# A change to a kernel

A Trainium2 kernel in raw Bass. Each change is traced through the code before it is run; then its result is given, and at the end why.

## The inputs

The reference program's inputs, by name, type and shape:

~~~text
x: float32 [4, 1024, 256]
ctx_768: float32 [4, 77, 192]
L0_xattn_Wq: float32 [256, 512]
L0_xattn_Wk: float32 [192, 512]
L0_xattn_Wv: float32 [192, 512]
L0_xattn_Wo: float32 [512, 256]
L0_xattn_bo: float32 [256]
L0_ffn_gate_w: float32 [256, 8]
L0_ffn_w1: float32 [8, 256, 1024]
L0_ffn_b1: float32 [8, 1024]
L0_ffn_w2: float32 [8, 1024, 256]
L0_ffn_b2: float32 [8, 256]
L1_xattn_Wq: float32 [256, 1024]
L1_xattn_Wk: float32 [192, 1024]
L1_xattn_Wv: float32 [192, 1024]
L1_xattn_Wo: float32 [1024, 256]
L1_xattn_bo: float32 [256]
L1_ffn_Wg: float32 [256, 16]
L1_ffn_bg: float32 [16]
L1_ffn_w1: float32 [16, 256, 256]
L1_ffn_b1: float32 [16, 1]
L1_ffn_w2: float32 [16, 256, 256]
L1_ffn_b2: float32 [16, 1]
L1_ffn_w3: float32 [16, 256, 256]
L1_ffn_b3: float32 [16, 1]
~~~

## The kernel

This version passes the check below. Parts that the changes do not touch are left out, as marked.

~~~python
import math
from contextlib import ExitStack
import concourse.bass as bass
from concourse import mybir
F32 = mybir.dt.float32
F32R = mybir.dt.float32r
U32 = mybir.dt.uint32
ALU = mybir.AluOpType
ACT = mybir.ActivationFunctionType
AX_X = mybir.AxisListType.X
P = 128
B, S, D = 4, 1024, 256
# ... lines 13 to 15 left out
DH = 64
KC = DC // DH
# ... lines 18 to 30 left out
E1, K1 = 16, 64
ROUNDS1, JOBS1, SLOTS1, FETCHED1 = K1 // 8, 2 * E1, 8, 10
# ... lines 33 to 40 left out
GELU_CR0, Y_CR0, READ_CR0 = NCK * FT + 2, 4, 2 * TPC
STAGE = max(WC0, HEADS[1] * D)
EPS = 1e-5
LOWEST = -3.0e38
class Program:
    def __init__(self, nc, ctx):
        self.nc, self.ctx = nc, ctx
        self.banks = ctx.enter_context(nc.psum_tensor("banks", [P, 8, 512], F32))
        self.bank = [self.banks[:, i, :] for i in range(8)]
        self.x = self.sb("x_res", [P, B * NT, D])
        self.mean = self.sb("mean", [P, B * NT])
        self.rstd = self.sb("rstd", [P, B * NT])
        self.shift = self.sb("shift", [P, B * NT])
        self.ident = self.sb("ident", [P, P])
        self.route_w = self.sb("route_w", [P, B, TOPK0])
        self.route_i = self.sb("route_i", [P, B, 8], U32)
        R = 2 * E1
        with ExitStack() as over:
            self.ffn_bias = self.sb("ffn_bias", [P, B, D], F32, over)
        with ExitStack() as over:
            self.wide, self.upper = self.sb("f1.wide", [P, 4, P], F32, over), self.sb("f1.upper_s", [P, 4, R], F32, over)
            self.e_arg, self.e_val = (self.sb(f"f1.{nm}", [P, 3, R], F32, over) for nm in ("e_arg", "e_val"))
            self.z_half = self.sb("f1.z_half", [P, 2, R], F32, over)
            self.pick, self.diff, self.diff_picked = (self.sb(f"f1.{nm}", [P, R], F32, over) for nm in ("pick", "diff", "diff_picked"))
        self.sb("ffn_bias_place", [P, B, D])
        with ExitStack() as over:
            self.stage = self.sb("stage", [P, STAGE], F32, over)
        with ExitStack() as over:
            self.xg = self.sb("f1.xg", [P, FETCHED1, D], F32, over)
            self.acts = self.sb("f1.acts", [P, 3, 2, KD * P], F32, over)
        self.sb("stage_place", [P, STAGE])
        self.w_hi, self.w_lo = [], []
        with ExitStack() as over:
            for j in range(TOPK0):
                self.w_hi.append(self.sb(f"f0.w_hi{j}", [P, WC0], F32R, over))
                self.w_lo.append(self.sb(f"f0.w_lo{j}", [P, WC0], F32R, over))
        self.gv = []
        with ExitStack() as over:
            for n in range(2):
                self.gv.append([self.sb(f"{nm}{n}", [P, *shape], F32R, over)
                                for nm, shape in (("g_hi", (KD, GW)), ("g_lo", (KD, GW)), ("v_hi", (NCH, D)), ("v_lo", (NCH, D)))])
                if n == 0:
                    self.sb("between", [P, 2 * WC0 - 2 * KD * GW - 2 * NCH * D], F32, over)
            self.w_next = self.sb("w_next", [P, 2, KC, HEADS[1] // 4 * P], F32, over)
        with ExitStack() as over:
            self.sb("until_w_next", [P, 2 * WC0 + 2 * KD * GW + 2 * NCH * D], F32, over)
            self.row0 = self.sb("f0.row0", [1, D], F32, over)
            self.meanT0 = self.sb("f0.meanT0", [P, KD, P], F32, over)
        with ExitStack() as over:
            self.sb("until_w1", [P, 2 * WC0 - 5 * WC1], F32, over)
            self.w1 = self.sb("f1.w", [P, SLOTS1, WC1], F32, over)
            self.sb("after_w1", [P, 2 * KD * GW + 2 * NCH * D - 3 * WC1], F32, over)
            self.xn_rows = self.sb("f1.xn", [P, NT, D], F32, over)
            self.lg = self.sb("f1.lg", [P, B // 2, CHK], F32, over)
        self.sb("weights", [P, 4 * WC0])
        with ExitStack() as over:
            self.xT_hi, self.xT_lo = self.sb("xT_hi", [P, KD, S], F32R, over), self.sb("xT_lo", [P, KD, S], F32R, over)
        with ExitStack() as over:
            self.w1_x = self.sb("f1.w_x", [P, 2, WC1], F32, over)
        self.sb("xT_place", [P, 2 * KD * S])
        pairs = [heads // 2 for heads in HEADS]
        with ExitStack() as over:
            kv0 = [self.sb(f"{nm}0", [P, pairs[0], B * NC], F32, over) for nm in ("kT", "vT")]
        with ExitStack() as over:
            self.xT_pair = self.sb("f1.xT", [P, 2, KD * 2 * P], F32, over)
            self.left = self.sb("f1.left", [P, CHK], F32, over)
            self.ex1 = self.sb("f1.ex", [P, CHK], F32, over)
# ... lines 108 to 113 stand in the diff
            kv1 = [self.sb(f"{nm}1", [P, pairs[1], B * NC], F32, over) for nm in ("kT", "vT")]
        with ExitStack() as over:
            self.w1_kv = self.sb("f1.w_kv", [P, 3, WC1], F32, over)
        self.sb("kv1_place", [P, 2 * pairs[1] * B * NC])
        self.kT, self.vT = zip(kv0, kv1)
        self.wg = self.sb("choice_wg", [P, KD, 3 * E1])
        self.bg = self.sb("choice_bg", [P, 1])
        self.first_row = self.sb("choice_first_row", [P, B // 2])
        self.bias = self.sb("choice_bias", [P, 3, E1])
        self.const_in, self.bias_in = self.sem("f1_const_in"), self.sem("f1_bias_in")
        self.weights_in = [self.sem(f"weights_in{n}") for n in range(2)]
        self.carry = self.sb("wait_carry", [P, 224])
        self.carries = 0
        self.one = self.sb("one", [P, 1])
    def wait_apart(self, engine, sem, value):
        engine.wait_ge(sem, value)
        spare = self.carry[:, self.carries:self.carries + 1]
        if engine is self.nc.vector:
            ins = engine.memset(spare, 0.0)
        else:
            ins = engine.tensor_tensor(spare, self.one[:], self.one[:], ALU.mult)
        self.carries += 1
        return ins
    def load_choice_constants(self, sp, wg_in, bg_in, first_row_in, b1_in, b2_in, b3_in):
        sp.dma_start(self.wg[:], wg_in.rearrange("(c p) e -> p c e", p=P)).then_inc(self.const_in, 16)
        sp.dma_start(self.bg[:], bg_in).then_inc(self.const_in, 16)
        sp.dma_start(self.first_row[:], first_row_in).then_inc(self.const_in, 16)
        for n, bi in enumerate((b1_in, b2_in, b3_in)):
            sp.dma_start(self.bias[:, n, :], bi.to_broadcast([P, E1])).then_inc(self.bias_in, 16)
    def query_weights(self, layer):
        pairs = HEADS[layer] // 2
        return (self.stage[:, 0:pairs * D].rearrange("p (c n) -> p c n", c=pairs),
                self.stage[:, STAGE // 2:STAGE // 2 + pairs * D].rearrange("p (c n) -> p c n", c=pairs))
    def sb(self, name, shape, dt=F32, ctx=None):
        ctx = ctx or self.ctx
        tile = ctx.enter_context(self.nc.sbuf_tensor(name, shape, dt))
        if -(-math.prod(shape[1:]) // HALF_LINE) % 2:
            ctx.enter_context(self.nc.sbuf_tensor(f"{name}.rest", [P, HALF_LINE], F32))
        return tile
    def sem(self, name):
        return self.ctx.enter_context(self.nc.semaphore(name))
class Front:
    def __init__(self, pr, gate_in, iota_in, w1_in, b1_in, w2_in, b2_in):
        self.pr = pr
        self.gate_in, self.iota_in, self.w1_in, self.b1_in, self.w2_in, self.b2_in = gate_in, iota_in, w1_in, b1_in, w2_in, b2_in
        def sb(nm, shape, dt=F32):
            return pr.sb(f"f0.{nm}", shape, dt)
        def sem(nm):
            return pr.sem(f"f0_{nm}")
        self.b1 = sb("b1", [P, JOBS0, FT])
        self.gate = sb("gate", [P, KD, E0])
        self.b2 = sb("b2", [E0, D])
        self.iota = sb("iota", [P, E0])
        self.mr = sb("mean_rstd", [P, B * NT])
        self.mr_sum = sb("mean_rstd_sum", [P, B])
        self.minus = sb("minus_ones", [P, D])
        self.ones_row = sb("ones_row", [1, P])
        self.ones = sb("ones", [P, 1])
        self.lg = sb("logits", [P, B, E0])
        self.top = sb("top", [P, B, 8])
        self.topi = sb("topi", [P, B, 8])
        self.best = sb("best", [P, B, 8])
        self.ez = sb("ez", [P, B, E0])
        self.tot = sb("tot", [P, B])
        self.rtot = sb("rtot", [P, B])
        self.probs = sb("probs", [P, B, E0])
# ... lines 180 to 231 left out
    def mean_rstd(self, dve, lo, hi):
# ... lines 233 to 235 left out
        dve.tensor_reduce(self.mr_sum[:, lo:hi], self.mr[:, cols].rearrange("p (b t) -> p b t", t=NT), AX_X,
                          ALU.add).then_inc(self.const_set, 1)
    def route_pe(self, pe, n, stage, lo, hi, half_of, sums, row, meanT, logits):
        if stage == 0:
            pe.wait_ge(self.const_set, 4 + n)
            for b in range(lo, hi):
                for k, (weight, rows) in enumerate(sums(b)):
                    pe.matmul(half_of(b)[0:1, :], weight, rows, start=(k == 0), stop=False)
# ... lines 244 to 282 left out
    def route_dve(self, dve, n, stage, lo, hi):
# ... lines 284 to 298 left out
        if stage == 2:
            dve.wait_ge(self.exp_done, n + 1)
            self.then(dve, dve.tensor_reduce(self.tot[:, part], ez[:, part, :], AX_X, ALU.add))
# ... lines 302 to 308 left out
            self.then(dve, dve.tensor_tensor(self.pair[:, part], top[:, part, 0], top[:, part, 1], ALU.add))
# ... lines 310 to 312 left out
        if stage == 3:
# ... lines 314 to 318 left out
            for b in range(lo, hi):
                dve.tensor_tensor(self.comb[:, b, :], hit[:, b, 0, :], hit[:, b, 1, :], ALU.add).then_inc(self.comb_done, 1)
class Choice:
    ROWS = 2 * E1
# ... lines 323 to 325 left out
    def __init__(self, pr):
        self.pr = pr
        def sem(nm):
            return pr.sem(f"f1_{nm}")
# ... lines 330 to 334 left out
        self.args_done, self.rows_made, self.weights_made = sem("args_done"), sem("rows_made"), sem("weights_made")
# ... lines 336 to 341 left out
        pr, cols = self.pr, bass.ts(b, NT)
# ... lines 343 to 350 left out
        pr, t = self.pr, self.TILES[n]
# ... lines 352 to 358 left out
        pr, t = self.pr, self.TILES[n]
# ... lines 360 to 378 left out
    def logits(self, pe, b, g, bank):
# ... lines 380 to 382 left out
        cols = slice(0, 2 * E1) if b % 2 else slice(E1, 3 * E1)
# ... lines 384 to 387 left out
                               skip_group_check=True)
        mm.then_inc(self.logits_done, 1)
    def take(self, dve, b, g, bank):
        lg, new = self.pr.lg[0:self.ALL, b // 2, bass.ts(g, 2 * P)], bank[0:self.ALL, bass.ts(g, 2 * P)]
        dve.wait_ge(self.logits_done, 2 * b + g + 1)
        if b % 2:
            dve.wait_ge(self.lg_taken, 2 * (b - 1) + g + 1)
            ins = dve.tensor_tensor(lg, lg, new, ALU.add)
        else:
            ins = dve.tensor_scalar(lg, new, self.pr.bg[0:self.ALL, 0:1], None, ALU.add)
        ins.then_inc(self.lg_taken, 1)
    def round(self, dve, q, r):
        n, cols = self.ALL, bass.ts(r, 8)
        left = self.pr.left[0:n, :]
        now = left if r else self.pr.lg[0:n, q, :]
        if r == 0:
            dve.wait_ge(self.lg_taken, 4 * q + 4)
            if q:
                dve.wait_ge(self.wide_turned, q)
        dve.max(self.pr.vals[0:n, cols], now).then_inc(self.vals_done, 1)
        dve.wait_ge(self.vals_done, q * ROUNDS1 + r + 1)
        if r == 0:
            dve.tensor_scalar(self.pr.nmax[0:n, :], self.pr.vals[0:n, 0:1], -1.0, None, ALU.mult).then_inc(self.nmax_done, 1)
        ins = dve.max_index(self.pr.idx[0:n, cols], self.pr.vals[0:n, cols], now)
        if r < ROUNDS1 - 1:
            ins = dve.match_replace(left, self.pr.vals[0:n, cols], now, LOWEST)
        self.then(dve, ins)
    def sums(self, act, q):
        n, pr = self.ALL, self.pr
        act.wait_ge(self.nmax_done, q + 1)
        act.activation(pr.ex1[0:n, :], pr.lg[0:n, q, :], ACT.Exp, bias=self.pr.nmax[0:n, :],
                       accum_out=self.pr.tot[0:n, :]).then_inc(self.exp_done, 1)
        if q:
            act.wait_ge(self.wide_turned, q)
        act.activation(self.pr.wide[0:n, 2, :], self.pr.nmax[0:n, :].to_broadcast([n, P]), ACT.Copy).then_inc(self.wide_act, 1)
        act.wait_ge(self.exp_done, 2 * q + 1)
        act.activation(self.pr.wide[0:n, 3, :], self.pr.tot[0:n, :].to_broadcast([n, P]), ACT.Copy).then_inc(self.wide_act, 1)
    def of_rows(self, half):
        return slice(self.ROWS * half, self.ROWS * (half + 1)), slice(None, None, -1) if half else slice(None)
    def widen_values(self, act, q):
        act.wait_ge(self.vals_done, ROUNDS1 * (q + 1))
        for half in range(2):
            at, way = self.of_rows(half)
            act.activation(self.pr.wide[at, 1, :].rearrange("p (a k) -> p a k", a=2),
                           self.pr.vals[at, way].unsqueeze(1).to_broadcast([self.ROWS, 2, K1]), ACT.Copy).then_inc(self.wide_act, 1)
    def widen_rows(self, dve, q):
        for half in range(2):
            at, way = self.of_rows(half)
            dve.tensor_scalar(self.pr.wide[at, 0, :].rearrange("p (a k) -> p a k", a=2),
                              self.pr.idx[at, way].unsqueeze(1).to_broadcast([self.ROWS, 2, K1]), self.pr.first_row[at, q:q + 1], None,
                              ALU.add).then_inc(self.wide_idx, 1)
    def turn_wide(self, pe, q, bank):
        n = self.ALL
        pe.wait_ge(self.wide_act, 4 * q + 4)
        pe.wait_ge(self.wide_idx, 2 * q + 2)
        for v in range(4):
            mm = pe.transpose(bank[:, bass.ts(v, n)], self.pr.wide[0:n, v, :], self.pr.ident[0:n, 0:n])
        mm.then_inc(self.wide_turned, 1)
    def choose(self, dve, q, bank):
        n, R = self.ALL, self.ROWS
        dve.wait_ge(self.wide_turned, q + 1)
        self.then(dve, dve.tensor_copy(self.pr.upper[:], bank[:, 0:4 * n].rearrange("p (v h c) -> p v h c", v=4, h=2)[:, :, 1, :]))
        l_row, l_val, l_nmax = (bank[:, n * v:n * v + R] for v in range(3))
        u_row, u_val, u_nmax = (self.pr.upper[:, v, :] for v in range(3))
        dve.tensor_tensor(self.pr.pick[:], l_val, u_val, ALU.is_ge)
        self.then(dve, dve.tensor_tensor(self.pr.diff[:], l_row, u_row, ALU.subtract))
        self.then(dve, dve.tensor_tensor(self.pr.diff_picked[:], self.pr.diff[:], self.pr.pick[:], ALU.mult))
# ... lines 455 to 460 stand in the diff
        dve.tensor_tensor(self.pr.e_arg[:, 1, :], self.pr.nmax_all[:], l_nmax, ALU.subtract).then_inc(self.args_done, 1)
        dve.tensor_tensor(self.pr.e_arg[:, 2, :], self.pr.nmax_all[:], u_nmax, ALU.subtract).then_inc(self.args_done, 1)
    def exponentials(self, act, q):
        act.wait_ge(self.args_done, 3 * q + 3)
        act.activation(self.pr.e_val[:], self.pr.e_arg[:], ACT.Exp).then_inc(self.exp_done, 1)
    def weigh(self, dve, q, bank):
        n, R = self.ALL, self.ROWS
        dve.wait_ge(self.exp_done, 2 * q + 2)
        for half, part in enumerate((bank[:, 3 * n:3 * n + R], self.pr.upper[:, 3, :])):
            ins = dve.tensor_tensor(self.pr.z_half[:, half, :], part, self.pr.e_val[:, 1 + half, :], ALU.mult)
        self.then(dve, ins)
        self.then(dve, dve.tensor_tensor(self.pr.z[:], self.pr.z_half[:, 0, :], self.pr.z_half[:, 1, :], ALU.add))
        self.then(dve, dve.reciprocal(self.pr.rz[:], self.pr.z[:]))
        for half in range(2):
            at, own = slice(K1 * half, K1 * half + K1), bass.ts(half, E1)
            dve.tensor_tensor(self.pr.gatew1[at, q, :], self.pr.e_val[at, 0, own], self.pr.rz[at, own], ALU.mult).then_inc(self.weights_made, 1)
def attention_phase(pr, block, name, heads, kT, vT, bo_in, load=None, front=None, after=None, choice_constants=None,
                    choice=None, fetch_first=None):
    nc = pr.nc
    groups = heads // GH
    pairs = heads // 2
    PASSES = B * groups
    UNITS = PASSES * NT
    AHEAD = 2
    LAG_T, LAG_AV, LAG_RES, LAG_ST, LAG_AG, LAG_FIN = 2, 3, 4, 6, 8, 9
    STEPS = UNITS + LAG_FIN + 1
    EXTRA = TURNED0 if front else 0
    ROUTE_AT, SPLIT_AT = 3 * NT - 1, 3 * NT + 4
    def place(u):
        q, t = divmod(u, NT)
        return q // groups, q % groups, q % 2, t
    def choosing(s):
        b, t = divmod(s - NT * groups - NT, NT * groups)
        return (b, t) if choice and 0 <= b < B - 1 else (None, None)
    NORMALISED_AT = {1: (0, 1), 2: (2, 3), 3: (4,), 4: (5,), 5: (6,), 6: (7,)}
    CHOICE_ROUNDS = (51, 53, 55, 57, 59, 61, 63, 64) if choice else ()
    SUMS_AT, LAST_ROUND_AT, MERGE_AT = (54, 64, 65) if choice else (-1,) * 3
    def prep_due(u):
        return u < UNITS + EXTRA and (u >= UNITS or place(u)[1] == 0)
    def preps_before(u):
        return sum(prep_due(v) for v in range(u))
    def finishes(u):
        return 0 <= u < UNITS and place(u)[1] == groups - 1
    def passes_done(u):
        return (u + 1) // (NT * groups)
    with ExitStack() as ctx:
        def sb(nm, shape, dt=F32):
            return pr.sb(f"{name}.{nm}", shape, dt, ctx)
        def sem(nm):
            return pr.sem(f"{name}_{nm}")
        def reach(engine, semaphore, count):
            if count > 0:
                engine.wait_ge(semaphore, count)
        layer = HEADS.index(heads)
        wqT, wo = pr.query_weights(layer)
        bo = sb("bo", [P, D])
        vtail = sb("vtail", [P, GP, TAILS])
        g_hi, g_lo, v_hi, v_lo = zip(*pr.gv)
        xT_hi, xT_lo = pr.xT_hi, pr.xT_lo
        ER = 3
        ex = sb("ex", [P, ER, GW])
        en = sb("en", [P, 2, PW])
        pT = sb("pT", [P, 2, PW])
        pT_hi = sb("pT_hi", [P, 2, PW], F32R)
        pT_lo = sb("pT_lo", [P, 2, PW], F32R)
        xn = sb("xn", [P, 2, D])
        mx = sb("mx", [P, 2, GH])
# ... lines 528 to 534 left out
        if load:
            own = KC * pairs // 2 * P
            own_w = [ex[:].rearrange("p a j -> p (a j)")[:, bass.ts(n, own)].rearrange("p (c n) -> p c n", c=KC)
# ... lines 538 to 565 left out
        FULL = NCH - 1
# ... lines 567 to 579 left out
        last_of, at = {}, 0
        def numbered(use, banks):
            nonlocal at
            before = max(last_of.get(k, 0) for k in banks)
            at += 1
            for k in banks:
                last_of[k] = at
            return at - 1, use, banks, before
        FIRST_USES = [numbered(use, banks) for use, banks in FIRST]
        uses = []
        for s in range(UNITS + max(EXTRA - AHEAD, 0)):
# ... lines 591 to 596 left out
            uses.append((now, at))
# ... lines 598 to 604 left out
        def setup(pe, banks, q, j):
            b, g = q // groups, q % groups
            if j < KD:
                for r in range(GP):
                    for odd in range(2):
                        rows = slice(DH * odd, DH * odd + DH)
                        mm = pe.matmul(pr.bank[banks[odd]][:, bass.ts(r, NC)], wqT[rows, g * GP + r, bass.ts(j, P)],
                                       kT[rows, g * GP + r, bass.ts(b, NC)], start=True, stop=True)
                return mm
            for c in V_USES[j - KD]:
                bank, at = pr.bank[banks[c % FULL // 2]], bass.ts(c % 2, D)
                if c < FULL:
                    for odd in range(2):
                        rows = slice(DH * odd, DH * odd + DH)
                        mm = pe.matmul(bank[rows, at], vT[rows, g * GP + c, b * NC:b * NC + DH], wo[rows, g * GP + c, :],
                                       start=True, stop=True)
                else:
                    for r in range(GP):
                        mm = pe.matmul(bank[r * TAILS:(r + 1) * TAILS, at], vtail[:, r, :], wo[:, g * GP + r, :],
# ... lines 624 to 660 left out
        def take_mean(dve, b):
# ... lines 662 to 664 left out
            dve.tensor_scalar(bare_ve[:, b, :], bare_mv[:, b, :, 1], EPS, None, ALU.add).then_inc(bare_ve_done, 1)
# ... lines 666 to 707 left out
        def _(pe):
            def project(n, m):
# ... lines 710 to 716 left out
                if n and m:
                    reach(pe, proj_copied, 2 * (OWN + m - 1))
                elif not n:
                    reach(pe, proj_copied, 2 * (m - 2))
                for c in range(KC):
                    for odd in range(2):
                        rows = slice(DH * odd, DH * odd + DH)
                        mm = pe.matmul(pr.bank[proj_banks(n, m)[odd]][:, 0:B * NC], w[rows, c, bass.ts(pp, P)], cT[rows, c, :],
# ... lines 725 to 730 left out
            def misc(n, use, banks, before):
# ... lines 732 to 735 left out
                reach(pe, misc_free, before)
# ... lines 737 to 741 left out
            def scores(u):
                _, _, p, t = place(u)
                reach(pe, sub_done, u - 1)
                reach(pe, tail_copied, u - 2)
# ... lines 746 to 754 left out
            def probs_transpose(u):
                pe.wait_ge(mul_done, u + 1)
                pe.wait_ge(sub_done, min(u + 2, UNITS))
                reach(pe, pT_copied, u)
# ... lines 759 to 763 left out
            def attend(u):
                p = place(u)[2]
                pe.wait_ge(pT_lo_done, u + 1)
                reach(pe, res_done, u)
# ... lines 768 to 834 left out
        def _(act):
# ... lines 836 to 854 left out
            def probT_copy(u):
                act.wait_ge(tr_done, u + 1)
                reach(act, av_done, u - 1)
# ... lines 858 to 933 left out
        def _(dve):
# ... lines 935 to 949 left out
            def score_sub(u):
                dve.wait_ge(max_done, u + 1)
                reach(dve, mul_done, u + 1 - ER)
# ... lines 953 to 955 left out
            def exp_sum(u):
                dve.wait_ge(exp_done, u + 1)
                dve.tensor_reduce(sm[:, u % 2, :], ex[:, u % ER, 0:GW].rearrange("p (h j) -> p h j", h=GH),
                                  AX_X, ALU.add).then_inc(sum_done, 1)
# ... lines 960 to 962 left out
            def residual(u):
# ... lines 964 to 968 left out
                dve.tensor_tensor(xt, xt, av_bank[:, 0:D], ALU.add).then_inc(res_done, 1)
# ... lines 970 to 978 left out
            def batch_mean(u):
                b, _, p, _ = place(u)
                dve.tensor_copy(pr.mean[:, bass.ts(b, NT)], mv[:, p, :, 0])
                dve.tensor_scalar(ve[:, p, :], mv[:, p, :, 1], EPS, None, ALU.add).then_inc(ve_done, 1)
# ... lines 983 to 1068 left out
        def _(pool):
            def normalise_probs(u):
                pool.wait_ge(rec_done, u + 1)
                reach(pool, tr_done, u - 1)
# ... lines 1073 to 1082 left out
            def add_bo(u):
# ... lines 1084 to 1086 left out
                pool.tensor_tensor(xt, xt, bo[:], ALU.add).then_inc(bo_added, 1)
# ... lines 1088 to 1121 left out
def ffn0_phase(pr, block, fr, att, next_wqT_in, next_wo_in):
# ... lines 1123 to 1132 left out
    with ExitStack() as ctx:
        def sb(nm, shape, dt=F32):
            return pr.sb(f"f0.{nm}", shape, dt, ctx)
        def sem(nm):
            return pr.sem(f"f0_{nm}")
# ... lines 1138 to 1222 left out
        def _(pe):
# ... lines 1224 to 1279 left out
            def body(b, first, last):
                for i in range(HT + LAG if last else HT):
                    if i < HT:
                        hidden(b, i)
                        if first:
                            for n, at in enumerate((COMBT_AT, COMBT2_AT)):
                                if i - at in (0, 1):
                                    weighted_b2(n, i - at)
# ... lines 1288 to 1299 left out
        def _(act):
# ... lines 1301 to 1330 left out
            def body(b, first, last):
                for i in range(HT):
                    gelu(b, i)
                    if first:
                        for n, at in enumerate((COMBT_AT, COMBT2_AT)):
                            if i == at + 1:
# ... lines 1337 to 1345 left out
        def _(dve):
# ... lines 1347 to 1368 left out
            def residual(b, i):
# ... lines 1370 to 1372 left out
                for t in range(TPC):
# ... lines 1374 to 1379 left out
                    dve.scalar_tensor_tensor(out=xt, in0=y_of(i, t), scalar=pr.route_w[:, b + shift, j:j + 1], in1=xt,
                                             op0=ALU.mult, op1=ALU.add).then_inc(y_read, 1)
# ... lines 1382 to 1385 left out
            def batch_stats(b):
# ... lines 1387 to 1392 left out
                dve.tensor_scalar(ve[:], mv[:, :, 1], EPS, None, ALU.add).then_inc(ve_done, 1)
# ... lines 1394 to 1398 left out
            def body(b, first, last):
                for i in range(HT + LAG_RES + 1 if last else HT):
                    if i < HT:
                        split_hidden(b, i)
                        if first:
                            if i == 0:
                                normalise(0, TURNED0)
                            if i == LAG:
                                dve.wait_ge(att["rstd_done"], B)
                                fr.mean_rstd(dve, 1, B)
                            for n, at in enumerate((COMBT_AT, COMBT2_AT)):
                                if i == at:
                                    combT_copy(n)
                            if i == ROUTE_AT + 3:
                                for stage in (0, 1):
                                    fr.route_dve(dve, 1, stage, 1, B)
                            if i - ROUTE_AT - 4 in (0, 1):
                                fr.route_dve(dve, 1, i - ROUTE_AT - 2, 1, B)
                        for t in preps_of_step(i, first, last):
                            if t + 1 < (NT if last else NT + TPC + 1):
                                normalise(b, t + 1)
                            prep_lo(b, t)
                        for piece in split_of_step(i, last):
                            split_lo(b, piece)
                    if (i >= LAG_RES or not first) and (i - LAG_RES) % FT == FT - 1:
                        residual(b, i - LAG_RES)
                    if not first and STATS_AT <= i < AGGR_AT:
                        tile_stats(b - 1, i - STATS_AT)
                    if not first and i == AGGR_AT:
                        batch_stats(b - 1)
            bodies_of(dve, body)
        @block.gpsimd
        def _(pool):
            def add_bias(b, t):
                shift = t // NT
                pr.wait_apart(pool, xn_ready, b * NT + t + 1)
                xt = pr.x[:, b * NT + t, :]
                pool.tensor_tensor(xt, xt, pr.ffn_bias[:, b + shift, :], ALU.add).then_inc(bias_added, 1)
            def rstd(b):
                pr.wait_apart(pool, ve_done, b + 1)
                pool.tensor_tensor(pr.rstd[:, bass.ts(b, NT)], ve[:], power[:], ALU.pow).then_inc(rstd_done, 1)
            pool.memset(power[:], -0.5).then_inc(rstd_done, 1)
            pool.wait_ge(rstd_done, 1)
            pool.wait_ge(att["rstd_done"], B)
            pool.wait_ge(att["res_done"], att["units"])
            for i in range(NT, B * NT):
                b, t = divmod(i, NT)
                n = i - NT
                r = pr.rstd[:, i:i + 1].to_broadcast([P, D])
                to, xt = acc[:, b - 1, t % 2, :], pr.x[:, i, :]
                if t < 2:
                    ins = pool.tensor_tensor(to, xt, r, ALU.mult)
                else:
                    if t >= 4:
                        pool.wait_ge(pool_acc_done, n - 1)
                    pool.tensor_tensor(scaled[:, t % 2, :], xt, r, ALU.mult).then_inc(scaled_done, 1)
                    pool.wait_ge(scaled_done, (b - 1) * (NT - 2) + t - 1)
                    pool.wait_ge(pool_acc_done, n - 1)
                    ins = pool.tensor_tensor(to, to, scaled[:, t % 2, :], ALU.add)
                ins.then_inc(pool_acc_done, 1)
            pool.wait_ge(bias_copied, 1)
            for t in range(TPC):
                add_bias(0, t)
            def body(b, first, last):
                for t in range(TPC, NT):
                    add_bias(b, t)
                if first:
                    pool.wait_ge(bias_copied, 2)
                if not first:
                    rstd(b - 1)
                if not last:
                    for t in range(NT, NT + TPC):
                        add_bias(b, t)
            bodies_of(pool, body)
# ... lines 1473 to 1478 stand in the diff
        self.pr, self.choice, self.xn_dram = pr, choice, xn_dram
        def sem(nm):
            return pr.sem(f"f1_{nm}")
        self.w_in = [sem(f"w_in{n}") for n in range(4)]
        self.xg_in = [sem(f"xg_in{n}") for n in range(FETCHED1)]
        self.in_T, self.in_copied = sem("in_T"), sem("in_copied")
# ... lines 1485 to 1490 stand in the diff
    def number(self, k):
        return sum(q == self.JOBS[k][0] for q, _ in self.JOBS[:k])
    def weights_in(self, n):
        return self.w_in[n % len(self.w_in)], 48 * (n // len(self.w_in) + 1)
    def load_of(self, k):
        q, e = self.JOBS[k]
        return len(self.LOADS) - 1 if q and e == 0 else self.LOADS.index(e)
    def fetch(self, pool, k):
        q, e = self.JOBS[k]
        if self.number(k) == 0:
            pool.wait_ge(self.choice.rows_made, 2 * q + 2)
            pool.wait_ge(self.choice.xn_sent, 32 * (q + 1))
        if k >= FETCHED1:
            pool.wait_ge(self.in_T, k - FETCHED1 + 1)
        pool.indirect_dma_start(self.pr.xg[:, k % FETCHED1, :], None, self.xn_dram[0:(q + 1) * B // 2 * S, :],
                                bass.IndirectOffsetOnAxis(ap=self.pr.rows1[:, q, e:e + 1], axis=0)
                                ).then_inc(self.xg_in[k % FETCHED1], 16)
    def fetch_first(self, pool):
        for k in range(self.EARLY):
            self.fetch(pool, k)
def experts_phase(pr, block, att, choice, ex, y_out, w1_in, w2_in, w3_in):
    nc = pr.nc
    LAST = B - 1
    OUT = ex.OUT
    SUMS_AT, WIDE_AT, EXP_AT = 4, 9, 10
    ROUNDS_BEFORE = {0: (0, 1), 1: (2,), 2: (3, 4), 3: (5,), 4: (6, 7)}
    ADDS = [*range(8), 13, 8, 15, 9, 17, 10, 19, 11, 20, 12, 21, 14, 22, 16, 23, 18, *range(24, JOBS1)]
    FETCHES = [[k] for k in (10, 11, 12)] + [[k, k + 1] for k in range(13, 23, 2)] + [[k] for k in range(23, JOBS1)]
    with ExitStack() as ctx:
        yo = pr.sb("f1.yo", [P, 2, OUT, D], F32, ctx)
        w_last = pr.sb("f1.w_last", [P, 2, WC1], F32, ctx)
        places = [*ex.places, w_last[:, 0, :], w_last[:, 1, :], ex.places[0]]
        xg, acts, bias = pr.xg, pr.acts, pr.bias
        in_bank, h_bank, y_bank = pr.bank[0], [pr.bank[2], pr.bank[3]], [pr.bank[4], pr.bank[5]]
        logits_bank, pair_bank, wide_bank = pr.bank[1], [pr.bank[6], pr.bank[7]], pr.bank[7]
        def reach(engine, semaphore, count):
            if count > 0:
                engine.wait_ge(semaphore, count)
        def act_in(n, k):
            return acts[:, n, k % 2, :]
        @block.sync
        def _(sp):
            def load_weights(first, end):
                for n in range(first, end):
                    e = ex.LOADS[n]
                    done, value = ex.weights_in(n)
                    reach(sp, done, value - 48)
                    for i, w_ap in enumerate((w1_in, w2_in, w3_in)):
                        sp.dma_start(places[e][:, bass.ts(i, KD * D)].rearrange("p (c o) -> p c o", c=KD),
                                     w_ap[e].rearrange("(c p) o -> p c o", p=P)).then_inc(done, 16)
            def send_batch(b):
                sp.wait_ge(choice.xn_done, (b + 1) * NT)
                reach(sp, choice.xn_sent, 16 * b)
                sp.dma_start(ex.xn_dram[b * S:(b + 1) * S, :].rearrange("(t p) d -> p t d", p=P),
                             pr.xn_rows[:]).then_inc(choice.xn_sent, 16)
            def write_batch(b):
                sp.wait_ge(att["res_done"], att["units"] // B * (b + 1))
                reach(sp, choice.x_written, 16 * b)
                sp.dma_start(y_out[b].rearrange("(t p) d -> p t d", p=P),
                             pr.x[:, b * NT:(b + 1) * NT, :]).then_inc(choice.x_written, 16)
            sp.wait_ge(att["res_done"], 1)
            load_weights(0, 2)
            for b in range(2):
                write_batch(b)
                send_batch(b)
            write_batch(2)
            sp.wait_ge(att["res_done"], att["units"] - NT)
# ... lines 1558 to 1566 left out
            sp.wait_ge(ex.y_done, ex.JOBS.index((1, E1 - 1)) + 1)
# ... lines 1568 to 1572 left out
        def _(pe):
            def turn(k):
                pe.wait_ge(ex.xg_in[k % FETCHED1], (k // FETCHED1 + 1) * 16)
                reach(pe, ex.in_copied, k)
# ... lines 1577 to 1582 left out
            def layer(k, n):
# ... lines 1584 to 1586 left out
                reach(pe, ex.relu_done[n], k)
# ... lines 1588 to 1592 left out
            def last_layer(k):
                pe.wait_ge(ex.relu_done[1], k + 1)
                reach(pe, ex.y_ready, k - 1)
# ... lines 1596 to 1602 left out
            for s in range(JOBS1 + 2):
# ... lines 1604 to 1616 left out
                if s + 1 < JOBS1:
                    turn(s + 1)
                if s < JOBS1:
                    layer(s, 0)
                if 1 <= s <= JOBS1:
                    layer(s - 1, 1)
                if s >= 2:
                    last_layer(s - 2)
        @block.scalar
        def _(act):
            def input_copy(k):
                act.wait_ge(ex.in_T, k + 1)
                reach(act, ex.h_done[0], k - 1)
                act.activation(act_in(0, k), in_bank[:, 0:KD * P], ACT.Copy).then_inc(ex.in_copied, 1)
            def relu(k, n):
                e = ex.JOBS[k][1]
                act.wait_ge(ex.h_done[n], k + 1)
                reach(act, ex.y_done if n else ex.h_done[1], k - 1)
                act.activation(act_in(n + 1, k), h_bank[n][:, 0:KD * P], ACT.Relu,
                               bias=bias[:, n, e:e + 1]).then_inc(ex.relu_done[n], 1)
            choice.exponentials(act, 0)
            act.wait_ge(pr.bias_in, 48)
            input_copy(0)
            for s in range(JOBS1 + 1):
                if s == 1:
                    for j in range(4):
                        choice.copy_pair(act, LAST, j, pair_bank[j % 2])
                if s + 1 < JOBS1:
                    input_copy(s + 1)
                if s < JOBS1:
                    relu(s, 0)
                if s >= 1:
                    relu(s - 1, 1)
                if s == SUMS_AT:
                    choice.sums(act, 1)
                if s == WIDE_AT - 1:
                    choice.widen_values(act, 1)
                if s == EXP_AT:
                    choice.exponentials(act, 1)
        @block.vector
        def _(dve):
            def weigh(k):
                (q, e), n = ex.JOBS[k], ex.number(k)
                dve.wait_ge(ex.y_done, k + 1)
                if n >= OUT:
                    dve.wait_ge(ex.added[q], 16 * (n - OUT + 1))
                dve.tensor_scalar(yo[:, q, n % OUT, :], y_bank[k % 2][:, 0:D], bias[:, 2, e:e + 1],
                                  pr.gatew1[:, q, e:e + 1], ALU.add, ALU.mult).then_inc(ex.y_ready, 1)
            choice.weigh(dve, 0, wide_bank)
            for n in range(NT):
                choice.normalise_dve(dve, LAST, n, att["rstd_done"])
            for g in range(2):
                choice.take(dve, LAST, g, logits_bank)
            dve.wait_ge(choice.weights_made, 2)
            for k in range(JOBS1):
                for r in ROUNDS_BEFORE.get(k, ()):
                    choice.round(dve, 1, r)
                if k == 5:
                    choice.widen_rows(dve, 1)
                if k == 6:
                    choice.choose(dve, 1, wide_bank)
                if k == 9:
                    choice.weigh(dve, 1, wide_bank)
                if k == Experts.ALONE:
                    dve.wait_ge(choice.weights_made, 4)
                weigh(k)
        @block.gpsimd
        def _(pool):
            def add_out(k):
                (q, e), n = ex.JOBS[k], ex.number(k)
# ... lines 1687 to 1693 stand in the diff
            for k in range(ex.EARLY, FETCHED1):
                ex.fetch(pool, k)
            for n, k in enumerate(ADDS):
# ... lines 1697 to 1704 stand in the diff
        wqT, wk, wv, wo, bo = zip(a0, a1)
        w1, b1, w2, b2 = f0
        fr = Front(pr, gate_in, iota_in, w1, b1, w2, b2)
        with nc.Block() as block:
            att = attention_phase(pr, block, "a0", HEADS[0], pr.kT[0], pr.vT[0], bo[0],
                                  load=(x_in, ident_in, ctxT_in, wk, wv, wqT[0], wo[0]), front=fr)
            ffn = ffn0_phase(pr, block, fr, att, wqT[1], wo[1])
            wg, bg, first_row, w1, b1, w2, b2, w3, b3 = f1
            choice = Choice(pr)
            ex = Experts(pr, choice, xn_dram)
            att = attention_phase(pr, block, "a1", HEADS[1], pr.kT[1], pr.vT[1], bo[1], after=ffn,
                                  choice_constants=(wg, bg, first_row, b1, b2, b3), choice=choice, fetch_first=ex.fetch_first)
            experts_phase(pr, block, att, choice, ex, y_out, w1, w2, w3)
def layout(inputs):
    import numpy as np
    def arr(name):
        return np.asarray(inputs[name])
    def whole(a):
        return np.ascontiguousarray(a)
    out = {
        "x_in": arr("x"),
        "ident_in": np.eye(P, dtype=np.float32),
        "iota_in": whole(np.broadcast_to(np.arange(E0, dtype=np.float32), (P, E0))),
        "ctxT_in": whole(np.tile(arr("ctx_768").transpose(2, 0, 1).reshape(KC, DH, B * NC).transpose(1, 0, 2), (2, 1, 1))),
        "gate_in": arr("L0_ffn_gate_w"),
        "f0_w1": arr("L0_ffn_w1"),
        "f0_b1": whole(arr("L0_ffn_b1").reshape(E0, FT, P).transpose(0, 2, 1)),
        "f0_w2": arr("L0_ffn_w2"),
        "f0_b2": arr("L0_ffn_b2"),
    }
    for layer in (0, 1):
        a = f"L{layer}_xattn_"
        out[f"a{layer}_wqT"] = whole(arr(a + "Wq").T)
        for w in ("k", "v"):
            halves = arr(a + "W" + w).reshape(KC, DH, HEADS[layer] // 4, 2, P).transpose(3, 1, 0, 2, 4)
            out[f"a{layer}_w{w}"] = halves.reshape(P, KC, HEADS[layer] // 4 * P)
        out[f"a{layer}_wo"] = arr(a + "Wo")
        out[f"a{layer}_bo"] = arr(a + "bo").reshape(1, D)
    pad = np.zeros((D, E1), np.float32)
    out["f1_wg"] = np.concatenate([pad, arr("L1_ffn_Wg"), pad], axis=1)
    out["f1_bg"] = np.tile(arr("L1_ffn_bg"), NCK * B).reshape(P, 1)
    first = np.arange(NCK)[:, None, None] * CHK + np.arange(B).reshape(2, B // 2).T[None] * S
    out["f1_first_row"] = np.tile(np.repeat(first, E1, axis=1).reshape(-1, 2), (2, 1)).astype(np.float32)
    for n in (1, 2, 3):
        out[f"f1_w{n}"] = arr(f"L1_ffn_w{n}")
        out[f"f1_b{n}"] = arr(f"L1_ffn_b{n}").reshape(1, E1)
    return {k: whole(v) for k, v in out.items()}
def build_all(nc, a, out):
    att = [[a[f"a{n}_{w}"] for w in ("wqT", "wk", "wv", "wo", "bo")] for n in (0, 1)]
    build(nc, a["x_in"], a["ident_in"], a["iota_in"], a["ctxT_in"], att[0], a["gate_in"],
          [a["f0_w1"], a["f0_b1"], a["f0_w2"], a["f0_b2"]], att[1],
          [a[k] for k in ("f1_wg", "f1_bg", "f1_first_row", "f1_w1", "f1_b1", "f1_w2", "f1_b2", "f1_w3", "f1_b3")],
          nc.dram_tensor("xn_rows", [B * S, D], F32).ap(), out)
def kernel(**inputs):
    import numpy as np
    from concourse import bacc
    from concourse.bass_utils import run_bass_kernel_spmd
    nc = bacc.Bacc("TRN2", target_bir_lowering=False, num_devices=1)
    arrays = layout(inputs)
    aps = {k: nc.dram_tensor(k, v.shape, mybir.dt.from_np(v.dtype), kind="ExternalInput").ap() for k, v in arrays.items()}
    out = nc.dram_tensor("out", (B, S, D), F32, kind="ExternalOutput").ap()
    build_all(nc, aps, out)
    r = run_bass_kernel_spmd(nc, [arrays], core_ids=[0])
    return np.asarray(r.results[0]["out"])
~~~

## The check

Each version is built for the chip and then run in the instruction-level simulator with its race detector on. The run must end, and the outputs must be finite and agree with the reference within bounds. A version can fail by a data race, a semaphore race, a deadlock, NaN or inf, wrong values, a read of memory that it has not written, or a refusal by the build. The simulator fills memory that was never written with NaN and refuses most reads of bytes that still belong to an earlier tile.

## Change 1, to the kernel above

~~~diff
--- before.py
+++ after.py
@@ -108,6 +108,7 @@
             self.vals, self.idx = self.sb("f1.vals", [P, K1], F32, over), self.sb("f1.idx", [P, K1], U32, over)
             self.best, self.nmax_all, self.z, self.rz = (self.sb(f"f1.{nm}", [P, R], F32, over) for nm in ("best", "nmax_all", "z", "rz"))
             self.rows1, self.gatew1 = self.sb("f1.rows", [P, B // 2, E1], U32, over), self.sb("f1.gatew", [P, B // 2, E1], F32, over)
+            self.rows_last = self.sb("f1.rows_last", [K1, E1], U32, over)
             self.nmax, self.tot = self.sb("f1.nmax", [P, 1], F32, over), self.sb("f1.tot", [P, 1], F32, over)
         self.sb("kv0_place", [P, 2 * pairs[0] * B * NC])
         with ExitStack() as over:
@@ -455,6 +456,8 @@
         for half in range(2):
             at, own = slice(K1 * half, K1 * half + K1), bass.ts(half, E1)
             dve.tensor_tensor(self.pr.rows1[at, q, :], u_row[at, own], self.pr.diff_picked[at, own], ALU.add).then_inc(self.rows_made, 1)
+        if q:
+            dve.tensor_tensor(self.pr.rows_last[:], u_row[at, own], self.pr.diff_picked[at, own], ALU.add).then_inc(self.rows_made, 1)
         dve.tensor_tensor(self.pr.nmax_all[:], l_nmax, u_nmax, ALU.min)
         self.then(dve, dve.tensor_tensor(self.pr.best[:], l_val, u_val, ALU.max))
         dve.tensor_tensor(self.pr.e_arg[:, 0, :], self.pr.best[:], self.pr.nmax_all[:], ALU.add).then_inc(self.args_done, 1)
@@ -1473,6 +1476,7 @@
         return {"rstd_done": rstd_done, "y_read": (y_read, B * HT // FT * TPC + READ_CR)}
 class Experts:
     OUT, EARLY, ALONE = 8, 4, 12
+    HALVES = 8
     JOBS = [(0, e) for e in range(ALONE)] + [(q, e) for e in range(ALONE, E1) for q in range(2)] + [(1, e) for e in reversed(range(ALONE))]
     LOADS = [0, 1, 2, 3, 4, 10, 11, 12, 5, 6, 7, 8, 9, 13, 14, 15, 0]
     def __init__(self, pr, choice, xn_dram):
@@ -1485,6 +1489,7 @@
         self.h_done, self.relu_done = ([sem(f"{nm}{n}") for n in range(2)] for nm in ("h_done", "relu_done"))
         self.y_done, self.y_ready = sem("y_done"), sem("y_ready")
         self.added = [sem(f"added{q}") for q in range(2)]
+        self.half_added = [sem(f"half_added{h}") for h in range(2)]
         pr = self.pr
         self.places = [pr.w1[:, n, :] for n in (3, 4, 0, 1, 2, 5, 6, 7)] + [pr.w1_x[:, n, :] for n in range(2)]
         self.places += [pr.w1_kv[:, n, :] for n in range(3)]
@@ -1687,7 +1692,17 @@
                 pool.wait_ge(ex.y_ready, k + 1)
                 if n == 0:
                     pool.wait_ge(choice.x_written, 32 * (q + 1))
-                reach(pool, ex.added[q], 16 * n)
+                reach(pool, ex.added[q], 16 * min(n, E1 - ex.HALVES))
+                if k >= JOBS1 - ex.HALVES:
+                    for h in range(2):
+                        reach(pool, ex.half_added[h], 16 * (n - E1 + ex.HALVES))
+                        if h and n == E1 - ex.HALVES:
+                            pool.wait_ge(choice.rows_made, 5)
+                        rows = pr.rows_last[:, e:e + 1] if h else pr.rows1[0:K1, 1, e:e + 1]
+                        pool.indirect_dma_start(y_out.rearrange("b s d -> (b s) d"), bass.IndirectOffsetOnAxis(ap=rows, axis=0),
+                                                yo[K1 * h:K1 * (h + 1), 1, n % OUT, :], None, compute_op=ALU.add
+                                                ).then_inc(ex.half_added[h], 16)
+                    return
                 pool.indirect_dma_start(y_out.rearrange("b s d -> (b s) d"),
                                         bass.IndirectOffsetOnAxis(ap=pr.rows1[:, q, e:e + 1], axis=0),
                                         yo[:, q, n % OUT, :], None, compute_op=ALU.add).then_inc(ex.added[q], 16)
@@ -1697,8 +1712,9 @@
                 add_out(k)
                 for later in FETCHES[n] if n < len(FETCHES) else ():
                     ex.fetch(pool, later)
-            for q in range(2):
-                pool.wait_ge(ex.added[q], 16 * E1)
+            pool.wait_ge(ex.added[0], 16 * E1)
+            for h in range(2):
+                pool.wait_ge(ex.half_added[h], 16 * ex.HALVES)
 def build(nc, x_in, ident_in, iota_in, ctxT_in, a0, gate_in, f0, a1, f1, xn_dram, y_out):
     with ExitStack() as ctx:
         pr = Program(nc, ctx)
~~~

### Trace

1. The hunks in order.
 - `Program`: `rows_last`, [64, 16] U32, 64 bytes per partition, in the overlay under `kv0_place`.
 - `choose`: for q = 1, one more DVE `tensor_tensor` into `rows_last`, with one more increment of `rows_made`.
 - `Experts`: `HALVES = 8`, and semaphores `half_added[0]` and `half_added[1]`.
 - `add_out`: the wait on `added[q]` becomes `16 * min(n, E1 - ex.HALVES)`. For k >= 24 the add is split in two DMAs of 64 partitions, counted on `half_added`.
 - Tail of the pool: waits for `added[0]` 256 and each `half_added` 128, in place of both `added` at 256.

2. Job numbers. `JOBS` gives k = 0..11 as (0, 0..11). Then 12 is (0,12), 13 is (1,12), 14 is (0,13), 15 is (1,13), 16 is (0,14), 17 is (1,14), 18 is (0,15), 19 is (1,15). Then 20..31 are (1, 11..0). For q = 0, n equals k up to 12, then k = 14, 16, 18 give n = 13, 14, 15. For q = 1, k = 13, 15, 17, 19 give n = 0..3 and k = 20..31 give n = 4..15. So k >= 24 is exactly q = 1, n = 8..15.

3. `rows_last` space. It adds 64 bytes, perhaps with one `.rest`. The place's size depends on `HEADS` and NC, whose lines are left out, so the total cannot be formed. The growth is small.

4. The new DVE instruction. After the loop, `at` is 64..127 and `own` is columns 16..31 (half = 1). Both inputs, `u_row` in `upper` and `diff_picked`, are SBUF and start at partition 64, the same quadrant, so the two-input hang condition is not met. The output starts at partition 0. The Trainium skill's held rule treats a changed output quadrant as a delay only. The inputs were completed behind `self.then`, as for the neighbouring `rows1` write. The expression equals the second half of `rows1`, moved to partitions 0..63.

5. Does the extra increment upset a waiter on `rows_made`? Choose(0) makes 1, 2; choose(1) makes 3, 4, 5. `fetch` waits 2 for q = 0 and 4 for q = 1; the first two increments of choose(1) are the `rows1` writes, issued ahead on the strict FIFO of DVE. The h = 1 add waits 5 before the first read of `rows_last` (n = 8), and later ones follow on the same pool queue. Closed by `pool.wait_ge(choice.rows_made, 5)`.

6. Do any waits on `added[1]` starve? Whole adds for q = 1 are now n = 0..7, total 128. `weigh` at n = 8 waits 16, at n = 11 waits 64, at n = 15 waits 128, all reachable. `add_out` at n = 8 waits 128, and for n = 9..15 `min` holds it at 128. The tail no longer waits for 256 there. No deadlock.

7. Are the split adds ordered? For n = 8, `reach(half_added, 0)` is no wait, but `added[1]` >= 128 has passed, so all whole adds have landed. For n = 9 each half waits 16, for n = 15 it waits 112, so each half is serial with itself. The halves carry different batches (`first` gives starts in different multiples of S), hence different rows of `y_out`. `yo` slots for n = 8..15 are 0..7 and nothing reuses them afterwards. The tail's 128 per half covers eight adds.

8. The `min` also applies when q = 0. What did it do before? The old line was `reach(pool, ex.added[q], 16 * n)`: the add of job n waited until every earlier add of that q had landed. Now:
 - n = 0, 1, 7: waits none, 16, 112, as before.
 - n = 8 (k = 8): waits 128, as before.
 - n = 9 (k = 9): waits 128 instead of 144, already met while the add of k = 8 may be in flight.
 - n = 12 (k = 12): waits 128 instead of 192.
 - n = 15 (k = 18): waits 128 instead of 240.
 For q = 0 there is no `half_added` substitute, because the branch `k >= JOBS1 - ex.HALVES` is never taken below 24.

9. Does another wait restore the order between k = 8 and k = 9? `ADDS` runs 13, 8, 15, 9. The add of 15 waits `y_ready` >= 16 and `added[1]` >= 16. `y_ready` 16 means weigh(15), behind weigh(14) (n = 13), which waits `added[0]` >= 96. The largest such wait is weigh(18), n = 15, at 128. None needs 144, so none implies the add of k = 8. The fetches between wait on `in_T`, and so on the turning of inputs, not on adds. The only wait above 128 on `added[0]` is the tail's 256, after all adds are issued.

10. Does the pool queue itself order them? The Trainium skill, on DMA, says two DMAs through the same engine are not ordered, and that an accumulate reads its destination and writes later, so another accumulate landing between is lost. The ordering that page gives a kernel author is the completion semaphore.

11. Do they touch the same bytes? Both q = 0 adds accumulate into rows of batches 0 and 1 of `y_out`. Each expert takes 64 of 1024 tokens per batch independently, so two experts share about four rows per batch on average; over n = 8..15 there are 28 pairs. A shared row is practically certain. So, of the adds of k = 8, 9, 10, 11, 12, 14, 16, 18, each and the next are unordered read-modify-writes of shared DRAM rows.

12. Is it also a semaphore race? Waits on `added[0]` up to 128 are met by n = 0..7 alone, since n = 8 is issued only after 128. The 256 needs every increment. No wait is ambiguous, so the failure is in the data.

13. Forecast. The split path for q = 1 holds; the cap written for it also removes serialisation from the q = 0 adds n = 9..15. The first pair met is k = 8 against k = 9 on `y_out`, unordered on every schedule. A data race is the likeliest first report; lost additions giving wrong values would be the later symptom.

Verdict before the run: it fails with a data race (chance of passing: 8 in 100).

### Result

The version failed with a data race.

~~~text
RaceCondition: Single-core race (core 0)
READ(out) without proper synchronization with prior op WRITE(out) that updates f1_added0 to 144, but this READ only waited on f1_added0 >= 128. Both are SDMA packets (numbered per (queue, engine) ring, over the whole run, in the order their producers registered them): prior is packet #33 on SWDGE queue 0 (qPoolDynamic) engine 6; current is packet #37 on SWDGE queue 0 (qPoolDynamic) engine 1: different SDMA engines of one queue, and nothing but a waited semaphore orders packets across engines. Remedy: wait the earlier DMA's semaphore before issuing the later one, or keep every packet of one des [cut]
Prior Instruction I-14376 :  PL DMACopy out=[dt.float32@out_set:[[256, 4096], [1, 256]]] in=[dt.float32@f1.yo_set:[[4096, 128], [1, 256]], dt.uint32@f1.rows_set+8:[[32, 128], [1, 1]], R[Pool_last_index_14374]] queue=qPoolDynamic mode=Copy oob_is_err=True cce_op=AluOpType.add single_packet=False ant_dge_precooked=False  update:S[f1_added0]+=16
Current Instruction I-14394 :  PL DMACopy out=[dt.float32@out_set:[[256, 4096], [1, 256]]] in=[dt.float32@f1.yo_set+256:[[4096, 128], [1, 256]], dt.uint32@f1.rows_set+9:[[32, 128], [1, 1]], R[Pool_last_index_14392]] queue=qPoolDynamic mode=Copy oob_is_err=True cce_op=AluOpType.add single_packet=False ant_dge_precooked=False  update:S[f1_added0]+=16
~~~

## Trying a fix

Step 8 found it, and steps 9 to 11 hold with it: the reported pair is k = 8, reading `rows1` column 8 and raising `f1_added0` to 144, and k = 9, column 9, which waited only 128. The repair must cap the count for q = 1 alone.

~~~diff
--- before.py
+++ after.py
@@ -1693,5 +1693,5 @@
                 if n == 0:
                     pool.wait_ge(choice.x_written, 32 * (q + 1))
-                reach(pool, ex.added[q], 16 * min(n, E1 - ex.HALVES))
+                reach(pool, ex.added[q], 16 * (min(n, E1 - ex.HALVES) if q else n))
                 if k >= JOBS1 - ex.HALVES:
                     for h in range(2):
~~~

For q = 0 the add of job n again waits 16 * n, so k = 9 waits 144 and k = 18 waits 240, counts that earlier adds alone supply. For q = 1 the cap stays at 128, all that `added[1]` reaches. No space is added. The remaining risk is in the split path, which the first fault hid: the two halves must touch different rows, and `rows_last` must not overlap live data. Batches differ by half, so a pass is likely. Chance of passing: 77 in 100.

The patched version passed the check.

The run confirms that restoring 16 * n for q = 0 removes the race, and that the split adds and `rows_last`, run together, meet the check; neither was tested alone, and the patched version was not run on a chip. The patch cures the fault. It gives up only the overlap of the q = 0 adds, which was never safe; the q = 1 split stays whole. No other printed place needs the mend.

## Why change 1 failed

The deciding rule is from the Trainium skill's DMA page: an accumulate reads its destination and writes it later, and its read is sure to come after an earlier DMA's write when the earlier DMA's completion semaphore has been waited on at its full count; the same engine or queue is not a substitute. Before the change, `reach(pool, ex.added[q], 16 * n)` protected these adds. By the same page a chip could lose additions on rows that both experts chose (not run).

The trace in hindsight. The forecast was right. Step 8 decided it: it ran the cap for q = 0 and set 128 against 144 at n = 9. Step 9 then showed that no other wait before the tail's 256 reaches 144, and steps 10 and 13 gave the rule and the pair.

Recounted, these hold: k = 20..31 give n = 4..15; the `weigh` waits are 96 at n = 13 and 128 at n = 15; the old waits at n = 12 and n = 15 are 192 and 240.

Step 3 rested on left-out lines for the space total; the patched version keeps the same tiles and passed the check, which settles it as far as the check goes. Step 11's count of shared rows is an estimate that the message does not test. The later symptom in step 13 belongs to the same fault, which the patched version lacks.

To carry over. When one of two streams that share a wait expression moves part of its increments to new semaphores, evaluate the altered wait for the other stream too. Each accumulating DMA there must still be ordered, here by a wait for the full count, after every earlier one that may touch the same bytes; adds to rows that cannot meet, as those of the two halves here, need no such wait between them.
